# A change to a kernel

A Trainium2 kernel in raw Bass. Each change is traced through the code before it is run; then its result is given, and at the end why.

## The inputs

The reference program's inputs, by name, type and shape:

~~~text
x: float32 [32, 64, 128]
ctx_1024: float32 [32, 64, 128]
mask_Bx1x1xS2_bk0: bool [32, 1, 1, 64]
L0_xattn_Wq: float32 [128, 128]
L0_xattn_Wk: float32 [128, 128]
L0_xattn_Wv: float32 [128, 128]
L0_xattn_Wo: float32 [128, 128]
L0_ffn_router_w: float32 [16, 128]
L0_ffn_router_bias: float32 [16]
L0_ffn_up_proj: float32 [16, 128, 64]
L0_ffn_gate_proj: float32 [16, 128, 64]
L0_ffn_down_proj: float32 [16, 64, 128]
L0_ffn_sh_gate: float32 [128, 128]
L0_ffn_sh_up: float32 [128, 128]
L0_ffn_sh_down: float32 [128, 128]
~~~

## The kernel

This version passes the check below. Parts that the changes do not touch are left out, as marked.

~~~python
from contextlib import ExitStack
import numpy as np
import concourse.bass as bass
from concourse import mybir
F32 = mybir.dt.float32
F32R = mybir.dt.float32r
U8 = mybir.dt.uint8
U32 = mybir.dt.uint32
ALU = mybir.AluOpType
ACT = mybir.ActivationFunctionType
AX_X = mybir.AxisListType.X
P = 128
BATCHES, S, D = 32, 64, 128
HEADS, DK = 16, 8
TOKENS = BATCHES * S
TILES = TOKENS // P
BPT = P // S
HG = HEADS // 2
ROWS = HG * DK
PAIRS = HEADS // 2
DV = DK + 1
PW = 32
EXPERTS, E_DIM = 16, 64
EPAIRS = EXPERTS // 2
UNITS = EPAIRS + 1
GT = 4
GROUPS = TILES // GT
GN = GT * P
SPREADS = 4
LN_EPS = 1e-5
W_MOE = 3 * UNITS * P
W_UNIT = 3 * P
W_STEP = W_MOE // TILES
W_LOADS = 4
W_LOAD = W_MOE // W_LOADS
SCORE_SCALE = float(DK) ** 0.5
def build_program(nc, x, x_t, ctx_nat, ctx_t, mask_row, mask_col, w_att, router_bias, w_moe, consts, out):
    stack = ExitStack()
    with stack:
        def sb(name, shape, dt=F32):
            return stack.enter_context(nc.sbuf_tensor(name, shape, dt))
        def sem(name):
            return stack.enter_context(nc.semaphore(name))
# ... lines 44 to 59 left out
        ctx_all = sb("ctx_all", [P, TILES, D])
        ctxt_all = sb("ctxt_all", [P, TOKENS])
        xt_all = sb("xt_all", [P, TOKENS])
        spread_all = sb("spread_all", [P, SPREADS, GN])
        xt2_hi = sb("xt2_hi", [P, TOKENS], F32R)
        xt2_lo = sb("xt2_lo", [P, TOKENS], F32R)
        comb_t = [sb(f"comb_t{h}", [P, P]) for h in range(2)]
        mrow8 = sb("mrow8", [P, TOKENS], U8)
        mcol8 = sb("mcol8", [P, TILES + BATCHES], U8)
        valid_col = sb("valid_col", [P, TILES])
        share_key = sb("share_key", [P, BATCHES])
        valid_key = sb("valid_key", [P, BATCHES])
        half_sb = sb("half_sb", [P, P])
# ... lines 73 to 107 left out
        half_tanh = sb("half_tanh", [P, TILES])
        w_top = sb("w_top", [P, TILES, 2])
        comb = sb("comb", [P, TILES, EXPERTS])
        comb_b = sb("comb_b", [P, TILES, EXPERTS])
        sig = [sb(f"sig{p}", [P, GN]) for p in range(2)]
        hid_u = [sb(f"hid_u{p}", [P, GN]) for p in range(2)]
        hid = [sb(f"hid{k}", [P, GN]) for k in range(3)]
        hid_hi = [sb(f"hid_hi{k}", [P, GN], F32R) for k in range(3)]
        hid_lo = [sb(f"hid_lo{k}", [P, GN], F32R) for k in range(3)]
        moe_t = sb("moe_t", [P, GN])
        spread = [spread_all[:, k, :] for k in range(SPREADS)]
        w_rows = nc.dram_tensor("w_rows", [2, EXPERTS, TILES // 2, P], F32).ap()
        banks = [stack.enter_context(nc.psum_tensor(f"bank{i}", [P, GN], F32)) for i in range(8)]
        s_x = [sem(f"s_xload{g}") for g in range(GROUPS)]
        s_xt = [sem(f"s_xtload{g}") for g in range(GROUPS)]
        s_ctx = [sem(f"s_ctxload{g}") for g in range(GROUPS)]
        s_ctxt = [sem(f"s_ctxtload{g}") for g in range(GROUPS)]
        s_const = sem("s_const")
# ... lines 126 to 167 left out
        s_at_sb = sem("s_at_sb")
        s_wo = sem("s_wo")
        s_x1 = sem("s_x1")
# ... lines 171 to 180 left out
        s_w_lo = sem("s_w_lo")
        s_logit = sem("s_logit")
        s_logit_sb = sem("s_logit_sb")
        s_top_v = sem("s_top_v")
        s_top_i = sem("s_top_i")
        s_top_f = sem("s_top_f")
        s_route = [sem(f"s_route{h}") for h in range(2)]
        s_tanh = sem("s_tanh")
        s_w_top = sem("s_w_top")
        s_comb = [sem(f"s_comb{h}") for h in range(2)]
        s_ct = sem("s_ct")
        s_ct_sb = sem("s_ct_sb")
        s_w_rows = sem("s_w_rows")
        s_spread = [sem(f"s_spread{k}") for k in range(SPREADS)]
        s_gate = sem("s_gate")
        s_up = sem("s_up")
# ... lines 197 to 216 left out
        pt_ps = [banks[7], banks[0]]
        pvt_ps = banks[1][:, 0:2 * P]
        pv_ps = banks[1][:, 2 * P:]
        at_ps, wo_ps, tail_ps = banks[2][:, 0:P], banks[2][:, P:2 * P], banks[4][:, 0:P]
        gate_ps = [banks[5], banks[7]]
        up_ps = [banks[6], banks[0]]
        ct_ps = [banks[3][:, 0:P], banks[2][:, 0:P]]
        moe_ps = banks[3]
        yt_ps = banks[4]
        yt_half = [banks[4], banks[1]]
        LEAD, TRAIL = -1, 3
        STEPS = 4
        def peel(step, t):
            step(t, t % 2, lambda lag: 0 <= t - lag < TILES)
        def pipeline(eng, step):
            for t in range(LEAD + 1, TILES):
                step(t, t % 2, lambda lag: 0 <= t - lag < TILES)
        def expert_slots(eng, slot, first):
            for m in range(first, UNITS):
                slot(0, m)
            with eng.Fori(0, GROUPS - 1) as i:
                for m in range(UNITS):
                    slot(i + 1, m)
            for m in range(2):
                slot(GROUPS, m)
        def exists(g, m, back=0):
            n = g * UNITS + m - back if isinstance(g, int) else 0
            return 0 <= n < GROUPS * UNITS
        def back_to_buffer(m):
            return {0: 1, 1: 3}.get(m, 2)
        def last_half(h):
            first = (GROUPS - 1) * GT + h * GT // 2
            return slice(first, first + GT // 2)
        def hid_pieces(g, m):
            last_unit = isinstance(g, int) and (g, m) == (GROUPS, 0)
            return [slice(h * GN // 2, (h + 1) * GN // 2) for h in range(2)] if last_unit else [slice(0, GN)]
        def wait_hid(eng, g, m):
            if m == 0:
                eng.wait_ge(s_hid_u, g * UNITS + 1)
            elif m > 0:
                eng.wait_ge(s_hid, g * EPAIRS + m)
            else:
                eng.wait_ge(s_hid, g * EPAIRS + (m + 1))
        def half_tiles(half):
            return slice(half * TILES // 2, (half + 1) * TILES // 2)
        def weigh_experts(ops, half):
            tiles = half_tiles(half)
            for k, dst in ((0, comb), (1, comb_b)):
                last = ops.tensor_tensor(dst[:, tiles, :], dst[:, tiles, :],
                                         w_top[:, tiles, k:k + 1].broadcast_to([P, TILES // 2, EXPERTS]), ALU.mult)
            last.then_inc(s_route[half], 1)
        def join_experts(eng, ops, half):
            tiles = half_tiles(half)
            eng.wait_ge(s_route[half], 1)
            ops.tensor_tensor(comb[:, tiles, :], comb[:, tiles, :], comb_b[:, tiles, :], ALU.add).then_inc(s_comb[half], 1)
        def w_slice(w, u, kind):
            c = (3 * u + kind) * P
            return w[:, c:c + P]
        block = stack.enter_context(nc.Block())
        @block.sync
        def _(sp):
            def load_group(g):
                cols, tiles = slice(g * GN, (g + 1) * GN), slice(g * GT, (g + 1) * GT)
                sp.dma_start(ctxt_all[:, cols], ctx_t[:, cols]).then_inc(s_ctxt[g], 16)
                sp.dma_start(ctx_all[:, tiles, :], ctx_view[:, tiles, :]).then_inc(s_ctx[g], 16)
                sp.dma_start(xt_all[:, cols], x_t[:, cols]).then_inc(s_xt[g], 16)
            def load_x(g):
                tiles = slice(g * GT, (g + 1) * GT)
                sp.dma_start(x_sb[:, tiles, :], x_view[:, tiles, :]).then_inc(s_x[g], 16)
            def load_experts(k):
                cols = slice(k * W_LOAD, (k + 1) * W_LOAD)
                sp.dma_start(w_moe_sb[:, cols], w_moe[:, cols]).then_inc(s_wmoe[k], 16)
            sp.dma_start(consts_sb[:, :], consts).then_inc(s_const, 16)
            load_group(0)
            load_group(1)
            load_x(0)
            load_group(2)
            load_experts(0)
            load_x(1)
            load_group(3)
            load_x(2)
            load_experts(1)
            load_x(3)
            load_experts(2)
            load_experts(3)
            def store_rows(half):
                sp.wait_ge(s_ct_sb, half + 1)
                sp.dma_start(w_rows[half].rearrange("e t k -> t e k"), comb_t[half][:, :]).then_inc(s_w_rows, 16)
            def spread_weights(n):
                g, pair = divmod(n, EPAIRS)
                if n >= SPREADS:
                    sp.wait_ge(s_hid, n - SPREADS + 1)
                for e in range(2):
                    rows = w_rows[g // 2, 2 * pair + e, (g % 2) * GT:(g % 2 + 1) * GT, :]
                    sp.dma_start(spread[n % SPREADS][e * E_DIM:(e + 1) * E_DIM, :],
                                 rows.rearrange("(o t) k -> o (t k)", o=1).broadcast_to([E_DIM, GN]))\
                        .then_inc(s_spread[n % SPREADS], 16)
            def store_result(n):
                sp.wait_ge(s_y, n + 1)
                tiles = slice(n * GT, (n + 1) * GT) if n < GROUPS - 1 else last_half(n - (GROUPS - 1))
                sp.dma_start(out_view[:, tiles, :], x_sb[:, tiles, :]).then_inc(s_out, 16)
            store_rows(0)
            sp.wait_ge(s_w_rows, 16)
            for n in range(GROUPS * EPAIRS):
                if n == EPAIRS + SPREADS:
                    store_rows(1)
                    sp.wait_ge(s_w_rows, 32)
                spread_weights(n)
                if n >= EPAIRS and n % EPAIRS == SPREADS + 1:
                    store_result(n // EPAIRS - 1)
            for n in range(GROUPS - 1, GROUPS + 1):
                store_result(n)
            sp.wait_ge(s_out, 16 * (GROUPS + 1))
        @block.gpsimd
        def _(pool):
            nc.gpsimd.memset(half_sb[:, :], 0.5).then_inc(s_half, 1)
            nc.gpsimd.memset(neg_half[:, :], -0.5).then_inc(s_half, 1)
            nc.gpsimd.memset(eps_sb[:, :], LN_EPS).then_inc(s_half, 1)
            nc.gpsimd.memset(v_all[:, GT:, :, :, :, :].rearrange("p t b j e d -> p (t b j e d)"), 0.0)\
                .then_inc(s_zero[1], 1)
            def rstd1_of(g):
                pool.wait_ge(s_mv1, g + 1)
                tiles = slice(g * GT, (g + 1) * GT)
                nc.gpsimd.tensor_tensor(veps1[:, tiles], mv1[:, tiles, 1], eps_sb[:, :], ALU.add).then_inc(s_veps1, 1)
                pool.wait_ge(s_veps1, g + 1)
                nc.gpsimd.tensor_tensor(rstd1[:, tiles], veps1[:, tiles], neg_half[:, :], ALU.pow).then_inc(s_rstd1, 1)
            def q_block(t, p, first):
                if not first:
                    pool.wait_ge(s_score[1], t - 1)
                nc.gpsimd.tensor_tensor(
                    q_blk[p][:, :, :, :],
                    q_all[:, bass.ds(t, 1), :, :].rearrange("p o g (c s) -> p (o g) c s", c=1).broadcast_to([P, 2, BPT, S]),
                    half_mask_sb.rearrange("p (o b e) -> p o b e", o=1, e=1).broadcast_to([P, 2, BPT, S]), ALU.mult)
            def k_blocks(t, p):
                for g in range(2):
                    last = nc.gpsimd.tensor_tensor(
                        k_blk[p][:, g, :, :],
                        k_all[:, bass.ds(t, 1), g, :].broadcast_to([P, HG, S]),
                        hmask_sb.rearrange("p (h o) -> p h o", o=1).broadcast_to([P, HG, S]), ALU.mult)
                last.then_inc(s_blk, 1)
# ... lines 357 to 364 left out
            LOW_WEIGHTS = ((0, 1, 2), (3, 4), (5, 6), (7, 8))
            def low_weights(u):
                cols = slice(u * W_UNIT, (u + 1) * W_UNIT)
                pool.wait_ge(s_w_hi, min(TILES, -(-(u + 1) * W_UNIT // W_STEP)))
                nc.gpsimd.tensor_tensor(w_lo[:, cols], w_moe_sb[:, cols], w_hi[:, cols].bitcast(F32),
                                        ALU.subtract).then_inc(s_w_lo, 1)
            def step(t, p, on):
                if on(-2):
                    if (t + 2) % GT == 0:
                        pool.wait_ge(s_q_sb, (t + 2) // GT + 1)
                        pool.wait_ge(s_k_sb, (t + 2) // GT + 1)
                    q_block(t + 2, p, first=False)
                if on(2):
                    pool.wait_ge(s_mv2, t - 1)
                    nc.gpsimd.tensor_tensor(veps2[p][:, :], mv2[p][:, 1:2], eps_sb[:, 0:1], ALU.add).then_inc(s_veps2, 1)
                    pool.wait_ge(s_veps2, t - 1)
                    nc.gpsimd.tensor_tensor(rstd2[p][:, :], veps2[p][:, :], neg_half[:, 0:1],
                                            ALU.pow).then_inc(s_rstd2, 1)
                    pool.wait_ge(s_rstd2, t - 1)
                    nc.gpsimd.tensor_scalar(bias2[p][:, :], mv2[p][:, 0:1], rstd2[p][:, :], -1.0, ALU.mult,
                                            ALU.mult).then_inc(s_bias2, 1)
                if on(-2):
                    k_blocks(t + 2, p)
                elif t - (TILES - 2) < len(LOW_WEIGHTS):
                    for u in LOW_WEIGHTS[t - (TILES - 2)]:
                        low_weights(u)
                if on(2):
                    cols = bass.ds((t - 2) * P, P)
                    pool.wait_ge(s_xt2_hi, t - 1)
                    nc.gpsimd.tensor_tensor(xt2_lo[:, cols], xt2[p][:, :], xt2_hi[:, cols].bitcast(F32),
                                            ALU.subtract).then_inc(s_xt2_lo, 1)
                if t == 1:
                    rstd1_of(1)
                if t in (3, 4):
                    rstd1_of(t - 1)
            pipeline(pool, step)
            for t in range(TILES, TILES + TRAIL):
                peel(step, t)
            pool.wait_ge(s_w_top, 2)
            weigh_experts(nc.gpsimd, 1)
            join_experts(pool, nc.gpsimd, 1)
        @block.scalar
        def _(act):
            act.dma_start(mcol8[:, :], mask_col).then_inc(s_mask_col, 16)
            act.dma_start(w_att_sb[:, :], w_att).then_inc(s_wproj, 16)
            act.dma_start(mrow8[:, 0:GN], mask_row[:, 0:GN].broadcast_to([P, GN])).then_inc(s_mask_row[0], 16)
            act.dma_start(mrow8[:, GN:], mask_row[:, GN:].broadcast_to([P, TOKENS - GN])).then_inc(s_mask_row[1], 16)
            act.dma_start(bias_sb[:, :], router_bias.broadcast_to([P, EXPERTS])).then_inc(s_bias, 16)
            act.wait_ge(s_wqc, 1)
            nc.scalar.mul(wqc_sb[:, :], wqc_ps, SCORE_SCALE).then_inc(s_wqc_sb, 1)
            def queries(g):
                act.wait_ge(s_q, g + 1)
                nc.scalar.copy(q_all[:, g * GT:(g + 1) * GT, :, :].rearrange("p t g s -> p g t s"),
                               q_ps[:, :].rearrange("p (g t s) -> p g t s", g=2, t=GT)).then_inc(s_q_sb, 1)
            def keys(g):
                act.wait_ge(s_k, g + 1)
                nc.scalar.copy(k_all[:, g * GT:(g + 1) * GT, :, :].rearrange("p t g s -> p g t s"),
                               k_ps[g][:, :].rearrange("p (g t s) -> p g t s", g=2, t=GT)).then_inc(s_k_sb, 1)
            def step(t, p, on):
                q = 1 - p
                if isinstance(t, int) and t == TILES - 4:
                    tanh_of(0)
                def transposed(h):
                    act.wait_ge(s_pt[h], t + 1)
                    nc.scalar.copy(prob_t[p][:, h * GT:(h + 1) * GT, :],
                                   pt_ps[h][:, :].rearrange("p (j q) -> p j q", q=P)).then_inc(s_pt_sb[h], 1)
                def exponentials(g):
                    act.wait_ge(s_sub[g], t + 2)
                    if (t + 1) % GT == 0:
                        act.wait_ge(s_rstd1, (t + 1) // GT + 1)
                    nc.scalar.activation(prob[q][:, g * GN:(g + 1) * GN], prob[q][:, g * GN:(g + 1) * GN], ACT.Exp,
                                         scale=rstd1[:, t + 1:t + 2]).then_inc(s_exp[g], 1)
                if on(0):
                    transposed(0)
                if on(2):
                    act.wait_ge(s_bias2, t - 1)
                    nc.scalar.activation(xn2[p][:, :], x_sb[:, bass.ds(t - 2, 1), :].rearrange("p o d -> p (o d)"),
                                         ACT.Identity, scale=rstd2[p][:, :], bias=bias2[p][:, :]).then_inc(s_xn2, 1)
                if on(1):
                    act.wait_ge(s_at, t)
                    nc.scalar.copy(att_t[q][:, :], at_ps[:, 0:P]).then_inc(s_at_sb, 1)
                if on(0):
                    transposed(1)
                if t == 2:
                    queries(3)
                if on(2):
                    act.wait_ge(s_xt2, t - 1)
                    cols = bass.ds((t - 2) * P, P)
                    nc.scalar.copy(xt2[p][:, :], tail_ps[:, 0:P])
                    nc.scalar.copy(xt2_hi[:, cols], tail_ps[:, 0:P]).then_inc(s_xt2_hi, 1)
                if t == LEAD:
                    queries(1)
                if on(-1):
                    exponentials(0)
                if on(0):
                    act.wait_ge(s_pvt, t + 1)
                    nc.scalar.copy(pvt_sb[:, :], pvt_ps).then_inc(s_pvt_sb, 1)
                if on(-1):
                    exponentials(1)
                if t == LEAD:
                    keys(1)
                if t == 0:
                    queries(2)
                    keys(2)
                if t == 2:
                    keys(3)
                if on(0):
                    if t % (TILES // W_LOADS) == 0:
                        act.wait_ge(s_wmoe[t // (TILES // W_LOADS)], 16)
                    cols = bass.ds(t * W_STEP, W_STEP)
                    nc.scalar.copy(w_hi[:, cols], w_moe_sb[:, cols]).then_inc(s_w_hi, 1)
                if t == TILES - 1:
                    weights_to_sbuf(0)
            def tanh_of(half):
                tiles = slice(half * TILES // 2, (half + 1) * TILES // 2)
                act.wait_ge(s_top_f, (half + 1) * TILES // 2)
                nc.scalar.activation(half_tanh[:, tiles], gap[:, tiles], ACT.Tanh, scale=0.5).then_inc(s_tanh, 1)
            def silu(g, m):
                n, r = g * UNITS + m, m % 2
                act.wait_ge(s_gate, n + 1)
                if exists(g, m, back=2):
                    act.wait_ge(s_hid_u, n - back_to_buffer(m) + 1)
                nc.scalar.activation(sig[r][:, :], gate_ps[r][:, :], ACT.Silu).then_inc(s_sig, 1)
            def high_part(g, m):
                n, k = g * UNITS + m, (m - 1) % 3
                wait_hid(act, g, m - 1)
                if exists(g, m, back=4):
                    act.wait_ge(s_down, n - 3)
                for cols in hid_pieces(g, m):
                    nc.scalar.copy(hid_hi[k][:, cols], hid[k][:, cols]).then_inc(s_hid_hi, 1)
            def weights_to_sbuf(half):
                act.wait_ge(s_ct, half + 1)
                nc.scalar.copy(comb_t[half][:, :], ct_ps[half]).then_inc(s_ct_sb, 1)
            def slot(g, m):
                if m == 2 and exists(g, m, back=UNITS):
                    act.wait_ge(s_down, g * UNITS)
                    nc.scalar.copy(moe_t[:, :], moe_ps[:, :]).then_inc(s_moe_sb, 1)
                if exists(g, m):
                    silu(g, m)
                if exists(g, m, back=1):
                    high_part(g, m)
                if isinstance(g, int) and (g, m) == (0, UNITS - 1):
                    weights_to_sbuf(1)
            queries(0)
            keys(0)
            peel(step, LEAD)
            pipeline(act, step)
            silu(0, 0)
            silu(0, 1)
            peel(step, TILES)
            high_part(0, 1)
            slot(0, 2)
            peel(step, TILES + 1)
            slot(0, 3)
            slot(0, 4)
            tanh_of(1)
            expert_slots(act, slot, 5)
            act.wait_ge(s_down, GROUPS * UNITS)
            for h in range(2):
                cols = slice(h * GN // 2, (h + 1) * GN // 2)
                nc.scalar.copy(moe_t[:, cols], moe_ps[:, cols]).then_inc(s_moe_sb, 1)
        @block.vector
        def _(dve):
            def moments(g):
                dve.wait_ge(s_x[g], 16)
                for t in range(g * GT, (g + 1) * GT):
                    nc.vector.bn_stats(stats1[:, t, :], x_sb[:, t, :]).then_inc(s_stat1, 1)
                dve.wait_ge(s_stat1, (g + 1) * GT)
                for t in range(g * GT, (g + 1) * GT):
                    last = nc.vector.bn_aggr(mv1[:, t, :], stats1[:, t, :])
                last.then_inc(s_mv1, 1)
            def mean_keys(g):
                dve.wait_ge(s_mask_row[min(g, 1)], 16)
                dve.wait_ge(s_cm, g + 1)
                dve.wait_ge(s_v, g + 1)
                cols = slice(g * GN, (g + 1) * GN)
                nc.vector.copy_predicated(
                    ctxt_all[:, cols].rearrange("p (c s) -> p c s", s=S), mrow8[:, cols].rearrange("p (c s) -> p c s", s=S),
                    cm_ps[g][:, 0:GT * BPT].rearrange("p (c o) -> p c o", o=1).broadcast_to([P, GT * BPT, S]))\
                    .then_inc(s_pred, 1)
            def values_to_sbuf(g):
                dve.wait_ge(s_v, g + 1)
                if g == 0:
                    dve.wait_ge(s_zero[0], 1)
                elif g == 1:
                    dve.wait_ge(s_zero[1], 1)
                for b in range(BPT):
                    rows = slice(b * S, (b + 1) * S)
                    share = share_key[rows, g * GT * BPT:(g + 1) * GT * BPT].rearrange("p (t b) -> p t b", b=BPT)
                    for e in range(2):
                        last = nc.vector.tensor_tensor(
                            v_all[e * S:(e + 1) * S, g * GT:(g + 1) * GT, b, :, e, 0:DK],
                            v_ps[g][rows, :].rearrange("p (t j e d) -> p t j e d", t=GT, e=2, d=DK)[:, :, :, e, :],
                            share[:, :, b].rearrange("p (t j d) -> p t j d", j=1, d=1).broadcast_to([S, GT, PAIRS, DK]),
                            ALU.mult)
                last.then_inc(s_v_sb, 1)
            def denominators(tiles):
                for e in range(2):
                    rows = slice(e * S, (e + 1) * S)
                    nc.vector.tensor_copy(
                        v_all[rows, tiles, :, :, e, DK].rearrange("p t b j -> p (t b) j"),
                        share_key[rows, tiles.start * BPT:tiles.stop * BPT].rearrange("p (c o) -> p c o", o=1)
                        .broadcast_to([S, (tiles.stop - tiles.start) * BPT, PAIRS])).then_inc(s_vden, 1)
            nc.vector.memset(v_all[:, 0:GT, :, :, :, :].rearrange("p t b j e d -> p (t b j e d)"), 0.0)\
                .then_inc(s_zero[0], 1)
            dve.wait_ge(s_mask_col, 16)
            nc.vector.tensor_scalar(valid_key[:, :], mcol8[:, TILES:], -1.0, 1.0, ALU.mult, ALU.add).then_inc(s_valid, 1)
            nc.vector.tensor_scalar(valid_col[:, :], mcol8[:, 0:TILES], -1.0, 1.0, ALU.mult, ALU.add).then_inc(s_valid, 1)
            dve.wait_ge(s_nvalid, 1)
            nc.vector.tensor_scalar(n_valid[:, :], count_ps[:, 0:BATCHES], 1.0, None, ALU.max).then_inc(s_cnt, 1)
            nc.vector.tensor_scalar(none_valid[:, :], count_ps[:, 0:BATCHES], 0.0, None, ALU.is_equal).then_inc(s_cnt, 1)
            dve.wait_ge(s_cnt, 2)
            nc.vector.reciprocal(inv_valid[:, :], n_valid[:, :]).then_inc(s_cnt, 1)
            nc.vector.tensor_tensor(share_key[:, :], valid_key[:, :], none_valid[:, :], ALU.add).then_inc(s_share, 1)
            dve.wait_ge(s_const, 16)
            nc.vector.tensor_scalar(center_sb[:, :], ident_sb, 1.0 / D, None, ALU.subtract).then_inc(s_center, 1)
            dve.wait_ge(s_cnt, 3)
            nc.vector.tensor_tensor(
                inv_half[:, :].rearrange("p (t b) -> p t b", b=BPT), inv_valid[:, :].rearrange("p (t b) -> p t b", b=BPT),
                half_mask_sb.rearrange("p (o b) -> p o b", o=1).broadcast_to([P, TILES, BPT]), ALU.mult).then_inc(s_ihalf, 1)
            dve.wait_ge(s_ihalf, 1)
            dve.wait_ge(s_valid, 2)
            nc.vector.tensor_tensor(
                w_mean[:, :].rearrange("p (t b) -> p t b", b=BPT), inv_half[:, :].rearrange("p (t b) -> p t b", b=BPT),
                valid_col[:, :].rearrange("p (t o) -> p t o", o=1).broadcast_to([P, TILES, BPT]), ALU.mult).then_inc(s_wmean, 1)
            dve.wait_ge(s_share, 1)
            denominators(slice(0, GT))
            mean_keys(0)
            values_to_sbuf(0)
            moments(0)
            mean_keys(1)
            values_to_sbuf(1)
            def top_two(half):
                tiles = half_tiles(half)
                shape = [P, TILES // 2, EXPERTS]
                iota_bc = iota_sb.rearrange("p (o e) -> p o e", o=1).broadcast_to(shape)
                dve.wait_ge(s_top_f, (half + 1) * TILES // 2)
                for k, dst in ((0, comb), (1, comb_b)):
                    nc.vector.tensor_tensor(dst[:, tiles, :], iota_bc, top_f[:, tiles, k:k + 1].broadcast_to(shape),
                                            ALU.is_equal)
            def two_weights(half):
                dve.wait_ge(s_tanh, half + 1)
                for k, sign in ((0, -0.5), (1, 0.5)):
                    last = nc.vector.tensor_scalar(w_top[:, half_tiles(half), k], half_tanh[:, half_tiles(half)], sign, 0.5,
                                                   ALU.mult, ALU.add)
                last.then_inc(s_w_top, 1)
            def step(t, p, on):
                q = 1 - p
                if on(2):
                    x1 = x_sb[:, bass.ds(t - 2, 1), :].rearrange("p o d -> p (o d)")
                    dve.wait_ge(s_wo, t - 1)
                    nc.vector.tensor_tensor(x1, x1, wo_ps[:, 0:D], ALU.add).then_inc(s_x1, 1)
                if on(3):
                    dve.wait_ge(s_logit, t - 2)
                    nc.vector.tensor_tensor(logit[q][:, :], tail_ps[:, 0:EXPERTS], bias_sb[:, :],
                                            ALU.add).then_inc(s_logit_sb, 1)
                if on(2):
                    dve.wait_ge(s_x1, t - 1)
                    nc.vector.memset(pause[:, 4 + p:5 + p], 0.0)
                    nc.vector.bn_stats(stats2[p][:, :], x1).then_inc(s_stat2, 1)
# ... lines 625 to 642 left out
                def row_max(g):
                    dve.wait_ge(s_score[g], t + 2)
                    nc.vector.tensor_reduce(smax[q][:, g * HG:(g + 1) * HG],
                                            score_ps[g][:, :].rearrange("p (h s) -> p h s", s=S), AX_X,
                                            ALU.max).then_inc(s_max[g], 1)
                if on(-1):
                    row_max(0)
                if on(1):
# ... lines 651 to 654 left out
                    nc.vector.tensor_tensor(
                        att[q][:, :, :].rearrange("p (j e) d -> p j e d", e=2), pv[:, :, :, 0:DK],
                        inv_den[q][:, :].rearrange("p (j e o) -> p j e o", e=2, o=1).broadcast_to([P, PAIRS, 2, DK]),
                        ALU.mult).then_inc(s_att, 1)
                if on(-1):
                    for g in range(2):
# ... lines 661 to 674 left out
                    values_to_sbuf(3)
                if t == 2:
                    denominators(slice(GT, TILES))
                    moments(2)
                if t == 3:
                    moments(3)
                if isinstance(t, int) and t == TILES - 4:
                    top_two(0)
                if isinstance(t, int) and t == TILES - 3:
                    two_weights(0)
                if isinstance(t, int) and t == TILES - 2:
                    dve.wait_ge(s_w_top, 1)
                    weigh_experts(nc.vector, 0)
                    join_experts(dve, nc.vector, 0)
            peel(step, LEAD)
            dve.wait_ge(s_bias, 16)
            def result(g):
                rows = x_sb[:, bass.ds(g * GT, GT), :]
                dve.wait_ge(s_yt, g + 1)
                nc.vector.tensor_tensor(rows, yt_ps[:, :].rearrange("p (t d) -> p t d", d=D), rows,
                                        ALU.add).then_inc(s_y, 1)
            def product(g, m):
                n, r = g * UNITS + m, m % 2
                dve.wait_ge(s_sig, n + 1)
                dve.wait_ge(s_up, n + 1)
                dst = hid_u[r] if m > 0 else hid[m % 3]
                nc.vector.tensor_tensor(dst[:, :], sig[r][:, :], up_ps[r][:, :], ALU.mult).then_inc(s_hid_u, 1)
            def low_part(g, m):
                n, k = g * UNITS + m, (m - 1) % 3
# ... lines 704 to 709 left out
            def weighted(g, m):
                n, r = g * UNITS + m, m % 2
                dve.wait_ge(s_hid_u, n + 1)
                k, turns = (m - 1) % SPREADS, EPAIRS // SPREADS
                dve.wait_ge(s_spread[k], (g * turns + (m - 1) // SPREADS + 1) * 32)
                nc.vector.tensor_tensor(hid[m % 3][:, :], hid_u[r][:, :], spread[k], ALU.mult).then_inc(s_hid, 1)
            def slot(g, m):
                if exists(g, m):
                    product(g, m)
                if exists(g, m, back=1):
                    low_part(g, m)
                if exists(g, m) and m > 0:
                    weighted(g, m)
                if m == 3 and exists(g, m, back=UNITS):
                    result(g - 1)
# ... lines 725 to 730 left out
            weighted(0, 1)
            slot(0, 2)
            slot(0, 3)
            peel(step, TILES + 2)
            slot(0, 4)
            slot(0, 5)
            top_two(1)
            two_weights(1)
            expert_slots(dve, slot, 6)
            for h in range(2):
                rows = x_sb[:, last_half(h), :]
                dve.wait_ge(s_yt, GROUPS + h)
                nc.vector.tensor_tensor(rows, yt_half[h][:, 0:GN // 2].rearrange("p (t d) -> p t d", d=D), rows,
                                        ALU.add).then_inc(s_y, 1)
        @block.tensor
        def _(pe):
            def keep_busy(products):
                for _ in range(products):
                    nc.tensor.matmul(score_ps[0][:, 0:P], half_sb[:, :], half_sb[:, :], start=True, stop=True)
            def key_means(g):
# ... lines 751 to 757 left out
                for i in range(GT):
                    t = g * GT + i
                    last = nc.tensor.matmul(cm_ps[g][:, i * BPT:(i + 1) * BPT], ctx_all[:, t, :],
                                            w_mean[:, t * BPT:(t + 1) * BPT], start=True, stop=True)
                last.then_inc(s_cm, 1)
            def values_of(g):
                pe.wait_ge(s_ctxt[g], 16)
# ... lines 765 to 780 left out
            def queries(g):
                pe.wait_ge(s_xt[g], 16)
                if g > 1:
                    pe.wait_ge(s_pred, g + 1)
                elif g == 1:
                    pe.wait_ge(s_q_sb, 1)
                by_heads(wqc_sb, xt_all, g, q_ps).then_inc(s_q, 1)
            def keys(g):
                pe.wait_ge(s_pred, g + 1)
                if g == GROUPS - 1:
                    pe.wait_ge(s_q_sb, GROUPS)
                elif g > 0:
                    pe.wait_ge(s_k_sb, g)
                by_heads(wk_sb, ctxt_all, g, k_ps[g]).then_inc(s_k, 1)
# ... lines 795 to 813 left out
            def values_as_rows(t):
                pe.wait_ge(s_pvt_sb, t + 1)
                for g in range(2):
                    last = nc.tensor.transpose(pv_ps[:, g * P:(g + 1) * P], pvt_sb[:, g * P:(g + 1) * P], ident_sb)
                last.then_inc(s_pv, 1)
            def attention_transposed(t, p):
                pe.wait_ge(s_att, t + 1)
                nc.tensor.transpose(at_ps, att[p][:, :, :].rearrange("p h d -> p (h d)"), ident_sb).then_inc(s_at, 1)
            def output_projection(t, p):
                pe.wait_ge(s_at_sb, t + 1)
                nc.tensor.matmul(wo_ps, att_t[p][:, :], wo_sb, start=True, stop=True).then_inc(s_wo, 1)
            def norm_transposed(t, p):
                pe.wait_ge(s_xn2, t + 1)
                if not (isinstance(t, int) and t < 1):
                    pe.wait_ge(s_logit_sb, t)
                nc.tensor.transpose(tail_ps, xn2[p][:, :], ident_sb).then_inc(s_xt2, 1)
            def router(t, p):
                pe.wait_ge(s_xt2_hi, t + 1)
                nc.tensor.matmul(tail_ps[:, 0:EXPERTS], xt2[p][:, :], wr_sb, start=True, stop=True).then_inc(s_logit, 1)
            def step(t, p, on):
                q = 1 - p
                once = isinstance(t, int)
                def transposes(h):
                    pe.wait_ge(s_exp[h], t + 1)
                    for j in range(GT):
                        c = (h * GT + j) * P
                        last = nc.tensor.transpose(pt_ps[h][:, j * P:(j + 1) * P], prob[p][:, c:c + P], ident_sb)
                    last.then_inc(s_pt[h], 1)
# ... lines 842 to 851 left out
                def scores(g):
                    if not (once and t < 0):
                        pe.wait_ge(s_sub[g], t + 1)
                    nc.tensor.matmul(score_ps[g][:, :], q_blk[q][:, g, :, :].rearrange("p b s -> p (b s)"),
                                     k_blk[q][:, g, :, :].rearrange("p h s -> p (h s)"), start=True,
                                     stop=True).then_inc(s_score[g], 1)
# ... lines 858 to 905 left out
                    values(0)
                    values(1).then_inc(s_pvt, 1)
                if on(2):
                    router(t - 2, p)
                if t == 0:
                    keys(2)
                if t == TILES - 1:
                    weights_as_rows(0)
            peel(step, LEAD)
            def three_products(out, w_parts, moving_parts, start, stop):
                (wh, wl), (mh, ml) = w_parts, moving_parts
                for k, (w, moving) in enumerate(((wh, mh), (wh, ml), (wl, mh))):
                    last = nc.tensor.matmul(out, w, moving, start=start and k == 0, stop=stop and k == 2)
                return last
            def sums_as_rows():
                for k in range(GT):
                    last = nc.tensor.transpose(yt_ps[:, k * P:(k + 1) * P], moe_t[:, k * P:(k + 1) * P], ident_sb)
                last.then_inc(s_yt, 1)
            def weights_as_rows(half):
                pe.wait_ge(s_comb[half], 1)
                pe.wait_ge(s_at_sb, TILES - 1 + half)
                nc.tensor.transpose(ct_ps[half], comb[:, half_tiles(half), :].rearrange("p t e -> p (t e)"),
                                    ident_sb).then_inc(s_ct, 1)
            def gate(g, m):
                n, r = g * UNITS + m, m % 2
                if m == 0:
                    pe.wait_ge(s_xt2_lo, g * GT + GT)
                if isinstance(g, int):
                    pe.wait_ge(s_w_lo, m + 1)
                if exists(g, m, back=2):
                    pe.wait_ge(s_sig, n - back_to_buffer(m) + 1)
                three_products(gate_ps[r][:, :], (w_slice(w_hi, m, 0), w_slice(w_lo, m, 0)), x_parts(g),
                               True, True).then_inc(s_gate, 1)
            def up(g, m):
                n, r = g * UNITS + m, m % 2
                if exists(g, m, back=2):
                    pe.wait_ge(s_hid_u, n - back_to_buffer(m) + 1)
                three_products(up_ps[r][:, :], (w_slice(w_hi, m, 1), w_slice(w_lo, m, 1)), x_parts(g),
                               True, True).then_inc(s_up, 1)
            def x_parts(g):
                return xt2_hi[:, bass.ds(g * GN, GN)], xt2_lo[:, bass.ds(g * GN, GN)]
            def slot(g, m):
                if exists(g, m):
                    gate(g, m)
                    up(g, m)
                down(g, m)
                if isinstance(g, int) and (g, m) == (0, UNITS - 1):
                    weights_as_rows(1)
            def down(g, m):
                n = g * UNITS + m
                if exists(g, m, back=2):
                    u = (m - 2) % UNITS
                    if u == 0 and exists(g, m, back=UNITS):
                        pe.wait_ge(s_moe_sb, g)
                    if isinstance(g, int) and (g, m) == (0, 2):
                        pe.wait_ge(s_x1, TILES)
                    for h, cols in enumerate(hid_pieces(g, m - 1)):
                        pe.wait_ge(s_hid_lo, n - 1 + h)
                        last = three_products(moe_ps[:, cols], (w_slice(w_hi, u, 2), w_slice(w_lo, u, 2)),
                                              (hid_hi[u % 3][:, cols], hid_lo[u % 3][:, cols]), u == 0,
                                              u == UNITS - 1 and cols.stop == GN)
                    last.then_inc(s_down, 1)
                    if u == 0 and exists(g, m, back=UNITS):
                        sums_as_rows()
            pipeline(pe, step)
            gate(0, 1)
            values_as_rows(TILES - 1)
            up(0, 1)
            pe.wait_ge(s_ct_sb, 1)
            attention_transposed(TILES - 1, 1)
            norm_transposed(TILES - 2, 0)
            output_projection(TILES - 1, 1)
            router(TILES - 2, 0)
            gate(0, 2)
            up(0, 2)
            down(0, 2)
            gate(0, 3)
            norm_transposed(TILES - 1, 1)
            up(0, 3)
            down(0, 3)
            router(TILES - 1, 1)
            expert_slots(pe, slot, 4)
            for h in range(2):
                pe.wait_ge(s_moe_sb, GROUPS + h)
                for k in range(GT // 2):
                    c = (h * GT // 2 + k) * P
                    last = nc.tensor.transpose(yt_half[h][:, k * P:(k + 1) * P], moe_t[:, c:c + P], ident_sb)
                last.then_inc(s_yt, 1)
def host_layout(inputs):
    a = {k: np.asarray(v) for k, v in inputs.items()}
# ... lines 996 to 999 left out
    def pairs(w):
        return w.transpose(1, 0, 2).reshape(D, EPAIRS, P)
# ... lines 1002 to 1011 left out
    iota = np.tile(np.arange(EXPERTS, dtype=np.float32), (P, 1))
# ... lines 1013 to 1019 left out
def kernel(**inputs):
    import concourse.bacc as bacc
    from concourse.bass_utils import run_bass_kernel_spmd
    nc = bacc.Bacc("TRN2", target_bir_lowering=False, num_devices=1)
    arrays = host_layout(inputs)
    args = {n: nc.dram_tensor(n, a.shape, mybir.dt.from_np(a.dtype), kind="ExternalInput").ap()
            for n, a in arrays.items()}
    out = nc.dram_tensor("out", (TOKENS, D), F32, kind="ExternalOutput").ap()
    build_program(nc, out=out, **args)
    r = run_bass_kernel_spmd(nc, [arrays], core_ids=[0])
    return r.results[0]["out"].reshape(BATCHES, S, D)
~~~

## The check

Each version is built for the chip and then run in the instruction-level simulator with its race detector on. The run must end, and the outputs must be finite and agree with the reference within bounds. A version can fail by a data race, a semaphore race, a deadlock, NaN or inf, wrong values, a read of memory that it has not written, or a refusal by the build. The simulator fills memory that was never written with NaN and refuses most reads of bytes that still belong to an earlier tile.

## Change 1, to the kernel above

~~~diff
--- before.py
+++ after.py
@@ -33,6 +33,7 @@
 W_STEP = W_MOE // TILES
 W_LOADS = 4
 W_LOAD = W_MOE // W_LOADS
+PARTS = (slice(0, GT), slice(GT, 2 * GT), slice(2 * GT, TILES))
 SCORE_SCALE = float(DK) ** 0.5
 def build_program(nc, x, x_t, ctx_nat, ctx_t, mask_row, mask_col, w_att, router_bias, w_moe, consts, out):
     stack = ExitStack()
@@ -63,7 +64,7 @@
         spread_all = sb("spread_all", [P, SPREADS, GN])
         xt2_hi = sb("xt2_hi", [P, TOKENS], F32R)
         xt2_lo = sb("xt2_lo", [P, TOKENS], F32R)
-        comb_t = [sb(f"comb_t{h}", [P, P]) for h in range(2)]
+        comb_t = [sb(f"comb_t{h}", [(part.stop - part.start) * EXPERTS, P]) for h, part in enumerate(PARTS)]
         mrow8 = sb("mrow8", [P, TOKENS], U8)
         mcol8 = sb("mcol8", [P, TILES + BATCHES], U8)
         valid_col = sb("valid_col", [P, TILES])
@@ -116,7 +117,7 @@
         hid_lo = [sb(f"hid_lo{k}", [P, GN], F32R) for k in range(3)]
         moe_t = sb("moe_t", [P, GN])
         spread = [spread_all[:, k, :] for k in range(SPREADS)]
-        w_rows = nc.dram_tensor("w_rows", [2, EXPERTS, TILES // 2, P], F32).ap()
+        w_rows = nc.dram_tensor("w_rows", [EXPERTS, TILES, P], F32).ap()
         banks = [stack.enter_context(nc.psum_tensor(f"bank{i}", [P, GN], F32)) for i in range(8)]
         s_x = [sem(f"s_xload{g}") for g in range(GROUPS)]
         s_xt = [sem(f"s_xtload{g}") for g in range(GROUPS)]
@@ -184,10 +185,10 @@
         s_top_v = sem("s_top_v")
         s_top_i = sem("s_top_i")
         s_top_f = sem("s_top_f")
-        s_route = [sem(f"s_route{h}") for h in range(2)]
+        s_route = [sem(f"s_route{h}") for h in range(len(PARTS))]
         s_tanh = sem("s_tanh")
         s_w_top = sem("s_w_top")
-        s_comb = [sem(f"s_comb{h}") for h in range(2)]
+        s_comb = [sem(f"s_comb{h}") for h in range(len(PARTS))]
         s_ct = sem("s_ct")
         s_ct_sb = sem("s_ct_sb")
         s_w_rows = sem("s_w_rows")
@@ -220,7 +221,7 @@
         at_ps, wo_ps, tail_ps = banks[2][:, 0:P], banks[2][:, P:2 * P], banks[4][:, 0:P]
         gate_ps = [banks[5], banks[7]]
         up_ps = [banks[6], banks[0]]
-        ct_ps = [banks[3][:, 0:P], banks[2][:, 0:P]]
+        ct_ps = [banks[3][0:GT * EXPERTS, 0:P], banks[3][0:GT * EXPERTS, 0:P], banks[2][:, 0:P]]
         moe_ps = banks[3]
         yt_ps = banks[4]
         yt_half = [banks[4], banks[1]]
@@ -257,18 +258,17 @@
                 eng.wait_ge(s_hid, g * EPAIRS + m)
             else:
                 eng.wait_ge(s_hid, g * EPAIRS + (m + 1))
-        def half_tiles(half):
-            return slice(half * TILES // 2, (half + 1) * TILES // 2)
-        def weigh_experts(ops, half):
-            tiles = half_tiles(half)
+        def weigh_experts(ops, part):
+            tiles = PARTS[part]
             for k, dst in ((0, comb), (1, comb_b)):
                 last = ops.tensor_tensor(dst[:, tiles, :], dst[:, tiles, :],
-                                         w_top[:, tiles, k:k + 1].broadcast_to([P, TILES // 2, EXPERTS]), ALU.mult)
-            last.then_inc(s_route[half], 1)
-        def join_experts(eng, ops, half):
-            tiles = half_tiles(half)
-            eng.wait_ge(s_route[half], 1)
-            ops.tensor_tensor(comb[:, tiles, :], comb[:, tiles, :], comb_b[:, tiles, :], ALU.add).then_inc(s_comb[half], 1)
+                                         w_top[:, tiles, k:k + 1].broadcast_to([P, tiles.stop - tiles.start, EXPERTS]),
+                                         ALU.mult)
+            last.then_inc(s_route[part], 1)
+        def join_experts(eng, ops, part):
+            tiles = PARTS[part]
+            eng.wait_ge(s_route[part], 1)
+            ops.tensor_tensor(comb[:, tiles, :], comb[:, tiles, :], comb_b[:, tiles, :], ALU.add).then_inc(s_comb[part], 1)
         def w_slice(w, u, kind):
             c = (3 * u + kind) * P
             return w[:, c:c + P]
@@ -299,15 +299,15 @@
             load_x(3)
             load_experts(2)
             load_experts(3)
-            def store_rows(half):
-                sp.wait_ge(s_ct_sb, half + 1)
-                sp.dma_start(w_rows[half].rearrange("e t k -> t e k"), comb_t[half][:, :]).then_inc(s_w_rows, 16)
+            def store_rows(part):
+                sp.wait_ge(s_ct_sb, part + 1)
+                sp.dma_start(w_rows[:, PARTS[part], :].rearrange("e t k -> t e k"), comb_t[part][:, :]).then_inc(s_w_rows, 16)
             def spread_weights(n):
                 g, pair = divmod(n, EPAIRS)
                 if n >= SPREADS:
                     sp.wait_ge(s_hid, n - SPREADS + 1)
                 for e in range(2):
-                    rows = w_rows[g // 2, 2 * pair + e, (g % 2) * GT:(g % 2 + 1) * GT, :]
+                    rows = w_rows[2 * pair + e, g * GT:(g + 1) * GT, :]
                     sp.dma_start(spread[n % SPREADS][e * E_DIM:(e + 1) * E_DIM, :],
                                  rows.rearrange("(o t) k -> o (t k)", o=1).broadcast_to([E_DIM, GN]))\
                         .then_inc(s_spread[n % SPREADS], 16)
@@ -318,9 +318,13 @@
             store_rows(0)
             sp.wait_ge(s_w_rows, 16)
             for n in range(GROUPS * EPAIRS):
+                if n == SPREADS:
+                    store_rows(1)
+                if n == EPAIRS:
+                    sp.wait_ge(s_w_rows, 32)
                 if n == EPAIRS + SPREADS:
-                    store_rows(1)
-                    sp.wait_ge(s_w_rows, 32)
+                    store_rows(2)
+                    sp.wait_ge(s_w_rows, 48)
                 spread_weights(n)
                 if n >= EPAIRS and n % EPAIRS == SPREADS + 1:
                     store_result(n // EPAIRS - 1)
@@ -400,9 +404,9 @@
             pipeline(pool, step)
             for t in range(TILES, TILES + TRAIL):
                 peel(step, t)
-            pool.wait_ge(s_w_top, 2)
-            weigh_experts(nc.gpsimd, 1)
-            join_experts(pool, nc.gpsimd, 1)
+            pool.wait_ge(s_w_top, 3)
+            weigh_experts(nc.gpsimd, 2)
+            join_experts(pool, nc.gpsimd, 2)
         @block.scalar
         def _(act):
             act.dma_start(mcol8[:, :], mask_col).then_inc(s_mask_col, 16)
@@ -422,8 +426,8 @@
                                k_ps[g][:, :].rearrange("p (g t s) -> p g t s", g=2, t=GT)).then_inc(s_k_sb, 1)
             def step(t, p, on):
                 q = 1 - p
-                if isinstance(t, int) and t == TILES - 4:
-                    tanh_of(0)
+                if t in (GT + 3, 2 * GT + 3):
+                    tanh_of(t // GT - 1)
                 def transposed(h):
                     act.wait_ge(s_pt[h], t + 1)
                     nc.scalar.copy(prob_t[p][:, h * GT:(h + 1) * GT, :],
@@ -473,11 +477,11 @@
                         act.wait_ge(s_wmoe[t // (TILES // W_LOADS)], 16)
                     cols = bass.ds(t * W_STEP, W_STEP)
                     nc.scalar.copy(w_hi[:, cols], w_moe_sb[:, cols]).then_inc(s_w_hi, 1)
-                if t == TILES - 1:
-                    weights_to_sbuf(0)
-            def tanh_of(half):
-                tiles = slice(half * TILES // 2, (half + 1) * TILES // 2)
-                act.wait_ge(s_top_f, (half + 1) * TILES // 2)
+                if t in (GT + 5, 2 * GT + 5):
+                    weights_to_sbuf(t // GT - 1)
+            def tanh_of(part):
+                tiles = PARTS[part]
+                act.wait_ge(s_top_f, tiles.stop)
                 nc.scalar.activation(half_tanh[:, tiles], gap[:, tiles], ACT.Tanh, scale=0.5).then_inc(s_tanh, 1)
             def silu(g, m):
                 n, r = g * UNITS + m, m % 2
@@ -492,9 +496,9 @@
                     act.wait_ge(s_down, n - 3)
                 for cols in hid_pieces(g, m):
                     nc.scalar.copy(hid_hi[k][:, cols], hid[k][:, cols]).then_inc(s_hid_hi, 1)
-            def weights_to_sbuf(half):
-                act.wait_ge(s_ct, half + 1)
-                nc.scalar.copy(comb_t[half][:, :], ct_ps[half]).then_inc(s_ct_sb, 1)
+            def weights_to_sbuf(part):
+                act.wait_ge(s_ct, part + 1)
+                nc.scalar.copy(comb_t[part][:, :], ct_ps[part]).then_inc(s_ct_sb, 1)
             def slot(g, m):
                 if m == 2 and exists(g, m, back=UNITS):
                     act.wait_ge(s_down, g * UNITS)
@@ -504,7 +508,7 @@
                 if exists(g, m, back=1):
                     high_part(g, m)
                 if isinstance(g, int) and (g, m) == (0, UNITS - 1):
-                    weights_to_sbuf(1)
+                    weights_to_sbuf(2)
             queries(0)
             keys(0)
             peel(step, LEAD)
@@ -517,7 +521,7 @@
             peel(step, TILES + 1)
             slot(0, 3)
             slot(0, 4)
-            tanh_of(1)
+            tanh_of(2)
             expert_slots(act, slot, 5)
             act.wait_ge(s_down, GROUPS * UNITS)
             for h in range(2):
@@ -594,18 +598,18 @@
             moments(0)
             mean_keys(1)
             values_to_sbuf(1)
-            def top_two(half):
-                tiles = half_tiles(half)
-                shape = [P, TILES // 2, EXPERTS]
+            def top_two(part):
+                tiles = PARTS[part]
+                shape = [P, tiles.stop - tiles.start, EXPERTS]
                 iota_bc = iota_sb.rearrange("p (o e) -> p o e", o=1).broadcast_to(shape)
-                dve.wait_ge(s_top_f, (half + 1) * TILES // 2)
+                dve.wait_ge(s_top_f, tiles.stop)
                 for k, dst in ((0, comb), (1, comb_b)):
                     nc.vector.tensor_tensor(dst[:, tiles, :], iota_bc, top_f[:, tiles, k:k + 1].broadcast_to(shape),
                                             ALU.is_equal)
-            def two_weights(half):
-                dve.wait_ge(s_tanh, half + 1)
+            def two_weights(part):
+                dve.wait_ge(s_tanh, part + 1)
                 for k, sign in ((0, -0.5), (1, 0.5)):
-                    last = nc.vector.tensor_scalar(w_top[:, half_tiles(half), k], half_tanh[:, half_tiles(half)], sign, 0.5,
+                    last = nc.vector.tensor_scalar(w_top[:, PARTS[part], k], half_tanh[:, PARTS[part]], sign, 0.5,
                                                    ALU.mult, ALU.add)
                 last.then_inc(s_w_top, 1)
             def step(t, p, on):
@@ -678,14 +682,15 @@
                     moments(2)
                 if t == 3:
                     moments(3)
-                if isinstance(t, int) and t == TILES - 4:
-                    top_two(0)
-                if isinstance(t, int) and t == TILES - 3:
-                    two_weights(0)
-                if isinstance(t, int) and t == TILES - 2:
-                    dve.wait_ge(s_w_top, 1)
-                    weigh_experts(nc.vector, 0)
-                    join_experts(dve, nc.vector, 0)
+                if t in (GT + 2, 2 * GT + 2):
+                    top_two(t // GT - 1)
+                if t in (GT + 3, 2 * GT + 3):
+                    two_weights(t // GT - 1)
+                if t in (GT + 4, 2 * GT + 4):
+                    part = t // GT - 2
+                    dve.wait_ge(s_w_top, part + 1)
+                    weigh_experts(nc.vector, part)
+                    join_experts(dve, nc.vector, part)
             peel(step, LEAD)
             dve.wait_ge(s_bias, 16)
             def result(g):
@@ -734,8 +739,8 @@
             peel(step, TILES + 2)
             slot(0, 4)
             slot(0, 5)
-            top_two(1)
-            two_weights(1)
+            top_two(2)
+            two_weights(2)
             expert_slots(dve, slot, 6)
             for h in range(2):
                 rows = x_sb[:, last_half(h), :]
@@ -909,8 +914,8 @@
                     router(t - 2, p)
                 if t == 0:
                     keys(2)
-                if t == TILES - 1:
-                    weights_as_rows(0)
+                if t in (GT + 5, 2 * GT + 5):
+                    weights_as_rows(t // GT - 1)
             peel(step, LEAD)
             def three_products(out, w_parts, moving_parts, start, stop):
                 (wh, wl), (mh, ml) = w_parts, moving_parts
@@ -921,10 +926,11 @@
                 for k in range(GT):
                     last = nc.tensor.transpose(yt_ps[:, k * P:(k + 1) * P], moe_t[:, k * P:(k + 1) * P], ident_sb)
                 last.then_inc(s_yt, 1)
-            def weights_as_rows(half):
-                pe.wait_ge(s_comb[half], 1)
-                pe.wait_ge(s_at_sb, TILES - 1 + half)
-                nc.tensor.transpose(ct_ps[half], comb[:, half_tiles(half), :].rearrange("p t e -> p (t e)"),
+            def weights_as_rows(part):
+                pe.wait_ge(s_comb[part], 1)
+                if part == 2:
+                    pe.wait_ge(s_x1, TILES)
+                nc.tensor.transpose(ct_ps[part], comb[:, PARTS[part], :].rearrange("p t e -> p (t e)"),
                                     ident_sb).then_inc(s_ct, 1)
             def gate(g, m):
                 n, r = g * UNITS + m, m % 2
@@ -950,15 +956,13 @@
                     up(g, m)
                 down(g, m)
                 if isinstance(g, int) and (g, m) == (0, UNITS - 1):
-                    weights_as_rows(1)
+                    weights_as_rows(2)
             def down(g, m):
                 n = g * UNITS + m
                 if exists(g, m, back=2):
                     u = (m - 2) % UNITS
                     if u == 0 and exists(g, m, back=UNITS):
                         pe.wait_ge(s_moe_sb, g)
-                    if isinstance(g, int) and (g, m) == (0, 2):
-                        pe.wait_ge(s_x1, TILES)
                     for h, cols in enumerate(hid_pieces(g, m - 1)):
                         pe.wait_ge(s_hid_lo, n - 1 + h)
                         last = three_products(moe_ps[:, cols], (w_slice(w_hi, u, 2), w_slice(w_lo, u, 2)),
@@ -971,13 +975,13 @@
             gate(0, 1)
             values_as_rows(TILES - 1)
             up(0, 1)
-            pe.wait_ge(s_ct_sb, 1)
             attention_transposed(TILES - 1, 1)
             norm_transposed(TILES - 2, 0)
             output_projection(TILES - 1, 1)
             router(TILES - 2, 0)
             gate(0, 2)
             up(0, 2)
+            pe.wait_ge(s_ct_sb, 2)
             down(0, 2)
             gate(0, 3)
             norm_transposed(TILES - 1, 1)
~~~

### Trace

1. Diff, in order.
- `PARTS` = tiles 0:4, 4:8, 8:16.
- `comb_t` becomes [64,128], [64,128], [128,128].
- `w_rows` becomes [16,16,128] in DRAM.
- `s_route` and `s_comb` grow from 2 to 3 semaphores each.
- `ct_ps` becomes bank 3 partitions 0:64 (twice), then bank 2.
- `weigh_experts`/`join_experts` index by part.
- sync: `store_rows(part)`, calls at n = 4 and n = 12, `s_w_rows` waits at 16, 32, 48.
- gpsimd: tail handles part 2 after `s_w_top` 3.
- scalar: `tanh_of` at t = 7, 11; `weights_to_sbuf` at t = 9, 13; part 2 in the tails.
- vector: `top_two` at t = 6, 10; `two_weights` at 7, 11; weigh/join at 8, 12; part 2 in the tail.
- tensor: `weights_as_rows` at t = 9, 13 and in slot (0, 8). The `s_x1` wait moves from `down` into part 2, and the `s_at_sb` wait inside `weights_as_rows` goes. The wait `s_ct_sb` 1 becomes 2, placed before `down(0, 2)`.

2. Are the new shapes legal? `comb[:, 0:4, :]` flattened is [128,64]. Its transpose is [64,128], which matches `banks[3][0:GT * EXPERTS, 0:P]` and `comb_t[0]`. Part 2 gives [128,128] into bank 2, matching `comb_t[2]`. ScalarE copies fp32 PSUM to SBUF, which the engine may do. The store writes [4,16,128] in DRAM from a 64-row tile, (t, e) being row t*16+e in both. Nothing here is refused on the printed lines. SBUF growth is only one small tile.

3. Do the DRAM indices agree? The spread reads `w_rows[2 * pair + e, g * GT:(g + 1) * GT, :]`. Group 0 needs tiles 0:4 (part 0, count 16). Group 1 needs 4:8 (part 1, waited at n = 8 with 32). Groups 2 and 3 need part 2, waited at n = 12 with 48, before n = 16. Each threshold is the full total of the stores issued so far, so it covers all of them. This closes.

4. Vector part arithmetic. `top_two(t // GT - 1)`: t = 6 gives 6//4 - 1 = 0, and t = 10 gives 2 - 1 = 1. `two_weights(t // GT - 1)`: t = 7 gives 0, t = 11 gives 1. `part = t // GT - 2`: t = 8 gives 0, t = 12 gives 3 - 2 = 1. So `s_comb[0]` rises in vector step 8 and `s_comb[1]` in vector step 12. These are right.

5. Is `s_top_f` >= 4 reachable at vector step 6? The logit of tile t-3 = 3 is taken in that step by `on(3)`. The lines that raise `s_top_f` are left out. `top_two(2)` needs 16 after `peel(step, TILES + 2)`, whose t-3 is 15, the same lag. The passing code required the same at its tail, so a lag of 3 fits, though the increment itself is unseen.

6. Scalar tanh arithmetic: `tanh_of(t // GT - 1)` gives part 0 at t = 7 and part 1 at t = 11. Only `tanh_of` is seen to raise `s_tanh`, reaching 1 at step 7 and 2 at step 11.

7. Tensor and scalar at t in (GT + 5, 2 * GT + 5) = (9, 13). The same expression `t // GT - 1` is used. At t = 9, 9 // 4 = 2, so the argument is 1, not 0. At t = 13, 13 // 4 = 3, so the argument is 2, not 1. Is this merely a relabelling? No: both functions select waits by part. The offset 5 crosses a multiple of GT, as the offset 4 does, but only the latter got `- 2`.

8. Tensor step 9 ends with `weights_as_rows(1)`, which issues `pe.wait_ge(s_comb[1], 1)`. The only source is `join_experts(dve, nc.vector, 1)` in vector step 12. No `weights_as_rows` ran earlier: t = -1 through 8 do not match. So `s_ct` is 0 when TensorE stops there.

9. Can the vector engine reach step 12 meanwhile? Vector step 11 runs `two_weights(1)`, which waits `s_tanh` >= 2. By step 6 that is raised at the start of scalar step 11. Scalar step 9, however, ends with `weights_to_sbuf(1)`, which does `act.wait_ge(s_ct, part + 1)`, that is `s_ct` >= 2. `s_ct` is raised only by `weights_as_rows`, on TensorE, which is held in step 9. A cycle therefore closes:
- TensorE step 9 waits for `s_comb[1]` from vector step 12;
- vector step 11 waits for `s_tanh` 2 from scalar step 11;
- scalar step 9 waits for `s_ct` 2 from TensorE.

10. Does an engine get around a wait? Each engine has its own instruction stream, and a wait written in it holds what follows. The Trainium skill's hang page, "Debugging Trainium Hangs", names an unsatisfiable set of semaphore waits as a usual cause. TensorE may pull a weight load ahead, but its matmuls stay in program order, and no pulled load raises `s_ct`.

11. A second independent hold supports this. Vector step 10 runs `row_max(0)`, waiting `s_score[0]` >= 12. The `scores` helper raises it for tile t+1. Its call sites are left out, but with one call per step, TensorE reaches 11 by step 9. Even without relying on this, the waits that step 9 above names are on printed lines.

12. Could something fail before the hang? Bank 3 would be newly written by the transpose that never starts, so its conflict with earlier users does not arise. The names of bank 3's earlier users are partly left out. The vector work for part 0 writes `comb[:, 0:4]` and waits `s_w_top` 1, raised by the last `tensor_scalar`, before weighing. The two `is_equal` outputs come before that `tensor_scalar` on the vector engine, so the `s_w_top` wait covers them too, and `s_route[0]` guards the join. Gap and `half_tanh` columns 0:4 are read after `s_top_f` 4 and `s_tanh` 1. No race is seen.

13. Remaining places, briefly. Sync waits at `store_rows(0)` for `s_ct_sb` >= 1, which never comes, so it stops too. Had TensorE gone on, part 0 would never be transposed, part 2 would be requested at t = 13 although its join is in the gpsimd tail, and `comb_t[0]` would be stored unwritten. All of these lie behind the hang. The moved `s_x1` wait and `s_ct_sb` 2 wait also come later.

14. Weighing: the cycle of step 9 holds on every schedule and precedes the wrong-part stores. The builder is not shown to reject it, and no operand looks illegal. The forecast is a deadlock, met in the ninth tile step from the `t // GT - 1` of TensorE and ScalarE.

Verdict before the run: it deadlocks (chance of passing: 2 in 100).

### Result

The version deadlocked.

~~~text
DeadlockException: Deadlock detected!
simulate(): machine quiescent with 43 timeline(s) still parked — deadlock:
  core 0 I-1328: parked on SemWait { wait: SyncWait { sync_type: semaphore, id: 152, ant_name: Some("s_score0"), wait_mode: sem_ge_imm, wait_value: Some(12), wait_reg: None }, receive_overhead_ns: 7 }
  core 0 I-2331: parked on SemWait { wait: SyncWait { sync_type: semaphore, id: 195, ant_name: Some("s_comb1"), wait_mode: sem_ge_imm, wait_value: Some(1), wait_reg: None }, receive_overhead_ns: 29 }
[cut]
~~~

## Trying a fix

Steps 7 to 9 of the trace found it: `s_comb1` at 1 is TensorE in `weights_as_rows(1)` at t = 9. `s_score0` at 12 is step 11's vector wait, `row_max(0)` at t = 10. Both t = 9 and 13 calls need `t // GT - 2`.

~~~diff
--- before.py
+++ after.py
@@ -479,5 +479,5 @@
                     nc.scalar.copy(w_hi[:, cols], w_moe_sb[:, cols]).then_inc(s_w_hi, 1)
                 if t in (GT + 5, 2 * GT + 5):
-                    weights_to_sbuf(t // GT - 1)
+                    weights_to_sbuf(t // GT - 2)
             def tanh_of(part):
                 tiles = PARTS[part]
@@ -916,5 +916,5 @@
                     keys(2)
                 if t in (GT + 5, 2 * GT + 5):
-                    weights_as_rows(t // GT - 1)
+                    weights_as_rows(t // GT - 2)
             peel(step, LEAD)
             def three_products(out, w_parts, moving_parts, start, stop):
~~~

At t = 9 and 13 both engines now handle parts 0 and 1, whose joins end vector steps 8 and 12, so every wait looks back. `s_ct` and `s_ct_sb` then count 1, 2, 3 in part order. The remaining risk is bank 3, now written from step 9 on: its earlier users are partly left out. They likely finish in the first steps. The `s_top_f` lag at t = 6 is also unseen. A pass is likely. Chance of passing: 89 in 100.

The patched version passed the check.

The run confirms that the calls at t = 9 and 13 complete in the simulator, with bank 3 written from t = 9; the patched version was not run on a chip. It cures the fault and gives up nothing. Neither edit was tested alone. The forecast's "every wait looks back" is false: `weights_to_sbuf` at t = 9 waits for TensorE's transpose of the same t. That `s_score0` is `row_max(0)` rests partly on left-out lines.

## Why change 1 failed

A part may be transposed only in a step by which its join can be made without the waiting engine. For parts 0 and 1, the join of part k ends vector step (k + 2) * GT, and the transposes come one step later, so both users must take `- 2` there, as `part = t // GT - 2` does.

Before the change nothing was derived: `weights_as_rows(0)` and `weights_to_sbuf(0)` had a fixed argument at t = TILES - 1, one step after the join.

A chip would hang as well (not run): the code's waits cannot be met, which the Trainium skill's page "Debugging Trainium Hangs" lists as a cause of kernel hangs.

The trace in hindsight. The forecast of a deadlock was right. Steps 7 and 8 decided it, by evaluating the index at t = 9 and finding the only source of `s_comb[1]` in vector step 12.

Step 14 is loose in "met in the ninth tile step": `pipeline` starts at t = 0, so t = 9 is its tenth trip.

Step 9's link through "vector step 11 waits for `s_tanh` 2" is a real wait, but the run did not reach it if the parked wait is `row_max(0)`. Step 11 had that nearer hold and its value. It assumed one `scores` call per step, from left-out call sites; the printed value fits that.

Step 5 rested on unseen `s_top_f` lines. The pass of the patched version settles that the thresholds of parts 0 and 1 can be met in the simulator.

To carry over. When one unrolled loop derives a part number from several trigger steps, evaluate each expression at every trigger value. Then check that the semaphore it waits for is raised by a step the other engines can reach while this one is held.
